# A change to a kernel

A Trainium2 kernel in Tile for eight cores. Each change is traced through the code before it is run; then its result is given, and at the end why.

## The inputs

From the reference program:

~~~python
kernel_name = 'mk_metaformer_d1_conv_nhwc128_321da1'
~~~

The reference program's inputs, by name, type and shape, before any split over the cores:

~~~text
x: bfloat16 [16, 128, 128, 128]
L0_conv_wq: bfloat16 [128, 128]
L0_conv_bq: bfloat16 [128]
L0_conv_wk: bfloat16 [128, 128]
L0_conv_bk: bfloat16 [128]
L0_conv_wv: bfloat16 [128, 128]
L0_conv_bv: bfloat16 [128]
L0_conv_wo: bfloat16 [128, 128]
L0_conv_bo: bfloat16 [128]
L0_conv_gamma: bfloat16 [128]
L0_conv_beta: bfloat16 [128]
L0_ffn_gate_w: bfloat16 [64, 128]
L0_ffn_gate_b: bfloat16 [64]
L0_ffn_weight1: bfloat16 [64, 129, 512]
L0_ffn_weight2: bfloat16 [64, 513, 128]
~~~

## The kernel

This version passes the check below.

~~~python
import numpy as np
from concourse import mybir, bass
from concourse.libnrt import PhysicalAddress
import concourse.replica_groups as rg
ALL = ("core_a", "core_b", "hbm")
P = 128
H = 128
W = 128
E = 64
F32 = mybir.dt.float32
BF = mybir.dt.bfloat16
I32 = mybir.dt.int32
U32 = mybir.dt.uint32
AF = mybir.ActivationFunctionType
OP = mybir.AluOpType
NT = 16384
NG = 16
GH = 8
def input_shard_spec():
    return {
        "x": (ALL, None, None, None),
        "L0_ffn_weight1": (ALL, None, None),
        "L0_ffn_weight2": (ALL, None, None),
    }
def _route(arm, r):
    dst = arm.logical - arm.logical % 8 + r
    ph = rg.logical_to_physical_core_id(dst, node_id_4=arm.node_id_4, trn_type="TRN2")
    pa = PhysicalAddress.from_phys(ph, node_id=arm.node_id_4)
    return pa.pnc, pa.rid, rg.get_dma_mask_from_physical(arm.pa.phys, ph)
def _mask_of(arm, src):
    base = arm.logical - arm.logical % 8
    a = rg.logical_to_physical_core_id(base + src, node_id_4=arm.node_id_4, trn_type="TRN2")
    b = rg.logical_to_physical_core_id(base, node_id_4=arm.node_id_4, trn_type="TRN2")
    return bin(rg.get_dma_mask_from_physical(a, b)).count("1")
def kernel(tc, ins, outs):
    nc = tc.nc
    x, out = ins["x"], outs[0]
    pid = nc.partition_id()
    v, s, g, te, sy = nc.vector, nc.scalar, nc.gpsimd, nc.tensor, nc.sync
    iota_np = np.tile(np.arange(128, dtype=np.float32), (128, 1))
    ident_np = np.eye(128, dtype=np.float32)
    hb = np.arange(128) // 16
    mask_np = np.where(hb[:, None] == hb[None, :], 0.0, -1e30).astype(np.float32)
    off_np = np.zeros((128, 64), np.float32)
    for q in range(8):
        off_np[:64, q * 8:q * 8 + 8] = 16 * q
        off_np[64:, q * 8:q * 8 + 8] = 16 * q + 8
    const_np = np.concatenate([iota_np, ident_np, mask_np, off_np], axis=1)
    const_d = nc.inline_tensor(const_np)
    from contextlib import ExitStack
    with ExitStack() as es:
        cp = es.enter_context(tc.sbuf_pool(name="const", bufs=1))
        big = es.enter_context(tc.sbuf_pool(name="big", bufs=1))
        wk = es.enter_context(tc.sbuf_pool(name="work", bufs=2))
        sm = es.enter_context(tc.sbuf_pool(name="small", bufs=4))
        dr = es.enter_context(tc.tile_pool(name="dram", bufs=1, space=bass.MemoryType.DRAM))
        pst = es.enter_context(tc.psum_pool(name="pst", bufs=2))
        pso = es.enter_context(tc.psum_pool(name="pso", bufs=2))
        psm = es.enter_context(tc.psum_pool(name="psm", bufs=1))
        X = [big.tile([P, H, W], BF, name=f"X{b}") for b in range(2)]
        xhp = es.enter_context(tc.sbuf_pool(name="xhp", bufs=2))
        XH = [xhp.tile([P, H, W], BF, name=f"XH{b}", tag="xh") for b in range(2)]
        tdram = dr.tile([2 * NT, W], BF, name="tdram")
        land = dr.tile([7, 4, P, 64 * W], BF, name="land")
        for c in range(8):
            sy.dma_start(out=X[0][:, 16 * c:16 * c + 16, :], in_=x[0, :, 16 * c:16 * c + 16, :])
        cst = cp.tile([P, 448], F32, name="cst")
        s.dma_start(out=cst[:], in_=const_d[:, :])
        iota, identf, hmask, offt = cst[:, 0:128], cst[:, 128:256], cst[:, 256:384], cst[:, 384:448]
        ident = cp.tile([P, P], BF, name="ident")
        v.tensor_copy(ident[:], identf)
        wall = cp.tile([P, 5, P], BF, name="wall")
        for i, n in enumerate(("wq", "wk", "wv", "wo")):
            s.dma_start(out=wall[:, i, :], in_=ins["L0_conv_" + n][:, :])
        gwn = cp.tile([E, W], BF, name="gwn")
        s.dma_start(out=gwn[:], in_=ins["L0_ffn_gate_w"][:, :])
        qk_b = cp.tile([1, 2, P], BF, name="qkb")
        s.dma_start(out=qk_b[:, 0, :], in_=ins["L0_conv_bq"][:].unsqueeze(0))
        s.dma_start(out=qk_b[:, 1, :], in_=ins["L0_conv_bk"][:].unsqueeze(0))
        gb = cp.tile([P, 2, W], BF, name="gb")
        s.dma_start(out=gb[:, 0, :], in_=ins["L0_conv_gamma"][:].partition_broadcast(P))
        s.dma_start(out=gb[:, 1, :], in_=ins["L0_conv_beta"][:].partition_broadcast(P))
        for c in range(8):
            sy.dma_start(out=X[1][:, 16 * c:16 * c + 16, :], in_=x[1, :, 16 * c:16 * c + 16, :])
        w1 = cp.tile([P, 8, 512], BF, name="w1")
        w2 = cp.tile([P, 8, 4, P], BF, name="w2")
        sy.dma_start(out=w1[:], in_=ins["L0_ffn_weight1"][:, 0:128, :].rearrange("e d h -> d e h"))
        sy.dma_start(out=w2[:], in_=ins["L0_ffn_weight2"][:, 0:512, :].rearrange("e (p j) o -> p e j o", j=4))
        b1n = cp.tile([8, 512], BF, name="b1n")
        b2n = cp.tile([8, P], BF, name="b2n")
        s.dma_start(out=b1n[:], in_=ins["L0_ffn_weight1"][:, 128, :])
        s.dma_start(out=b2n[:], in_=ins["L0_ffn_weight2"][:, 512, :])
        eps5 = cp.tile([P, 2], F32, name="eps5")
        v.memset(eps5[:, 0:1], 1e-6)
        v.memset(eps5[:, 1:2], 1e-5)
        wT = cp.tile([P, 3, P], BF, name="wT")
        for j, i in enumerate((0, 1, 3)):
            pt = pst.tile([P, 1024], BF, name="pt")
            te.transpose(pt[:, :P], wall[:, i, :], ident[:])
            v.tensor_copy(wT[:, j, :], pt[:, :P])
        gw2 = cp.tile([P, 2, P], BF, name="gw2")
        v.memset(gw2[:], 0)
        pt = pst.tile([P, 1024], BF, name="pt")
        te.transpose(pt[:, :E], gwn[:], ident[:E, :E])
        v.tensor_copy(gw2[:, 0, 0:E], pt[:, :E])
        v.tensor_copy(gw2[:, 1, E:2 * E], pt[:, :E])
        b1T = cp.tile([P, 8, 4], F32, name="b1T")
        b2T = cp.tile([P, 8], F32, name="b2T")
        pt = pst.tile([P, 1024], BF, name="pt")
        for j in range(4):
            te.transpose(pt[:, 8 * j:8 * j + 8], b1n[:].rearrange("e (p j) -> e j p", j=4)[:, j, :], ident[:8, :8])
        te.transpose(pt[:, 32:40], b2n[:], ident[:8, :8])
        v.tensor_copy(b1T[:].rearrange("p e j -> p j e"), pt[:, 0:32].rearrange("p (j e) -> p j e", j=4))
        v.tensor_copy(b2T[:], pt[:, 32:40])
        def stats(st, n, eps_col, tag):
            d = sm.tile([P, n], F32, name="d_" + tag)
            vv = sm.tile([P, n], F32, name="v_" + tag)
            rs = sm.tile([P, n], F32, name="r_" + tag)
            mn = sm.tile([P, n], F32, name="m_" + tag)
            v.tensor_tensor(d[:], st[:, :, 1], st[:, :, 4], OP.subtract)
            v.tensor_tensor(vv[:], st[:, :, 2], st[:, :, 5], OP.add)
            v.scalar_tensor_tensor(d[:], d[:], 32.0, d[:], OP.mult, OP.mult)
            v.tensor_tensor(vv[:], vv[:], d[:], OP.add)
            s.activation(rs[:], vv[:], AF.Ln, bias=eps5[:, eps_col:eps_col + 1], scale=1.0 / 128)
            s.activation(rs[:], rs[:], AF.Exp, scale=-0.5)
            v.tensor_tensor(mn[:], st[:, :, 1], st[:, :, 4], OP.add)
            v.tensor_scalar(mn[:], mn[:], 0.5, None, OP.mult)
            return mn, rs
        def normalise(dst, src, mn, rs, g0):
            for i in range(GH):
                v.tensor_scalar(dst[:, g0 + i, :], src[:, g0 + i, :], mn[:, i:i + 1], rs[:, i:i + 1], OP.subtract, OP.mult)
        a1o = cp.tile([P, 8, 16], BF, name="a1o")
        a2o = cp.tile([P, 8, 16], BF, name="a2o")
        pland = cp.tile([P, 7, 1024 + 16], BF, name="pland")
        g.memset(pland[:], 0)
        cand = []
        cc = es.enter_context(tc.collective(
            replica_groups=[list(range(8))],
            shared_outs=[land[:], a1o[:], a2o[:], pland[:]], sems=9))
        def send_half(b, hf):
            st = 2 * b + hf
            for arm in tc.SwitchCoreId([mybir.EngineType.Pool], n=128):
                r = arm.logical % 8
                if r == 0:
                    if st == 0:
                        cc.wait_entry_barrier(synchronizes=[land[:, 0]])
                    cc.wait_inc(cc.sems[st], sum(_mask_of(arm, k) for k in range(1, 8)), acquire=[land[:, st]])
                else:
                    pp, rid, m = _route(arm, 0)
                    cc.remote_dma(land[r - 1, st], X[b][:, 64 * hf:64 * hf + 64, :].rearrange("p h w -> p (h w)"),
                                  remote_sem=cc.sems[st], pid=pp, routing_id=rid, dma_engine_mask=m)
            with tc.If(pid == 0):
                sy.dma_start(out=out[b, :, 64 * hf:64 * hf + 64, :], in_=X[b][:, 64 * hf:64 * hf + 64, :])
                for k in range(1, 8):
                    sy.dma_start(out=out[2 * k + b, :, 64 * hf:64 * hf + 64, :].rearrange("c h w -> c (h w)"), in_=land[k - 1, st])
        for b in range(2):
            G = psm.tile([P, 512], F32, name="G")
            for gi in range(NG):
                g0 = gi * GH
                st = sm.tile([P, GH, 6], F32, name="st1")
                for i in range(GH):
                    v.bn_stats(st[:, i, :], X[b][:, g0 + i, :])
                mn, rs = stats(st, GH, 0, "a")
                normalise(XH[b], X[b], mn, rs, g0)
                g.tensor_tensor(X[b][:, g0:g0 + GH, :], X[b][:, g0:g0 + GH, :],
                                gb[:, 1, :].unsqueeze(1).broadcast_to([P, GH, W]), OP.add)
                pt = pst.tile([P, 1024], BF, name="pt")
                for i in range(GH):
                    te.transpose(pt[:, i * P:(i + 1) * P], XH[b][:, g0 + i, :], ident[:])
                xt = wk.tile([P, 1024], BF, name="xt")
                s.copy(xt[:], pt[:])
                for i in range(GH):
                    te.matmul(G[:, :P], lhsT=xt[:, i * P:(i + 1) * P], rhs=xt[:, i * P:(i + 1) * P],
                              start=(gi == 0 and i == 0), stop=(gi == NG - 1 and i == GH - 1))
            Gs = wk.tile([P, P], BF, name="Gs")
            v.tensor_copy(Gs[:], G[:, :P])
            sp = psm.tile([P, 512], F32, name="sp")
            te.matmul(sp[:, 0:P], lhsT=Gs[:], rhs=wT[:, 0, :], start=True, stop=True)
            T1 = wk.tile([P, P], BF, name="T1")
            v.tensor_copy(T1[:], sp[:, 0:P])
            bqs = sm.tile([1, P], BF, name="bqs")
            v.tensor_scalar(bqs[:], qk_b[:, 0, :], float(NT), None, OP.mult)
            sp = psm.tile([P, 512], F32, name="sp")
            te.matmul(sp[:, 0:P], lhsT=T1[:], rhs=wT[:, 1, :], start=True, stop=False)
            te.matmul(sp[:, 0:P], lhsT=bqs[:], rhs=qk_b[:, 1, :], start=False, stop=True)
            am = wk.tile([P, P], F32, name="am")
            v.tensor_tensor(am[:], sp[:, 0:P], hmask, OP.add)
            nm = sm.tile([P, 1], F32, name="nm")
            v.tensor_reduce(nm[:], am[:], mybir.AxisListType.X, OP.max)
            v.tensor_scalar(nm[:], nm[:], -1.0 / 128, None, OP.mult)
            A = wk.tile([P, P], F32, name="A")
            zz = sm.tile([P, 1], F32, name="zz")
            s.activation(A[:], am[:], AF.Exp, bias=nm[:], scale=1.0 / 128, accum_out=zz[:])
            v.reciprocal(zz[:], zz[:])
            Ab = wk.tile([P, P], BF, name="Ab")
            v.tensor_scalar(Ab[:], A[:], zz[:], None, OP.mult)
            sp = psm.tile([P, 512], F32, name="sp")
            te.matmul(sp[:, 0:P], lhsT=Ab[:], rhs=wT[:, 2, :], start=True, stop=True)
            U = wk.tile([P, P], BF, name="U")
            v.tensor_copy(U[:], sp[:, 0:P])
            sp = psm.tile([P, 512], F32, name="sp")
            te.matmul(sp[:, 0:P], lhsT=wall[:, 2, :], rhs=U[:], start=True, stop=True)
            MT = wk.tile([P, P], BF, name="MT")
            v.tensor_copy(MT[:], sp[:, 0:P])
            cd = big.tile([P, 136], F32, name=f"cand{b}")
            ci = big.tile([P, 64], U32, name=f"ci{b}")
            cand.append((cd, ci))
            tts = []
            for gi in range(NG):
                g0 = gi * GH
                po = pso.tile([P, 1024], F32, name="po")
                for n in range(2):
                    te.matmul(po[:, 512 * n:512 * n + 512], lhsT=MT[:],
                              rhs=XH[b][:, g0 + 4 * n:g0 + 4 * n + 4, :].rearrange("p h w -> p (h w)"), start=True, stop=True)
                st = sm.tile([P, GH, 6], F32, name="st2")
                for i in range(GH):
                    v.bn_stats(st[:, i, :], po[:, i * W:(i + 1) * W])
                mn, rs = stats(st, GH, 1, "b")
                u = wk.tile([P, GH, W], BF, name="u")
                for i in range(GH):
                    v.scalar_tensor_tensor(u[:, i, :], po[:, i * W:(i + 1) * W], rs[:, i:i + 1], gb[:, 0, :], OP.mult, OP.mult)
                v.tensor_tensor(X[b][:, g0:g0 + GH, :], X[b][:, g0:g0 + GH, :], u[:], OP.add)
                if gi % 8 == 7:
                    send_half(b, gi // 8)
                if gi % 2 == 1:
                    g.dma_start(out=tdram[b * NT:(b + 1) * NT, :].rearrange("(c h) w -> c h w", c=P)[:, g0 - 8:g0 + 8, :],
                                in_=X[b][:, g0 - 8:g0 + 8, :])
                st = sm.tile([P, GH, 6], F32, name="st3")
                for i in range(GH):
                    v.bn_stats(st[:, i, :], X[b][:, g0 + i, :])
                mn, rs = stats(st, GH, 1, "c")
                normalise(XH[b], X[b], mn, rs, g0)
                pt = pst.tile([P, 1024], BF, name="pt")
                for i in range(GH):
                    te.transpose(pt[:, i * P:(i + 1) * P], XH[b][:, g0 + i, :], ident[:])
                tt = wk.tile([P, 1024], BF, name="tt")
                s.copy(tt[:], pt[:])
                tts.append(tt)
                if gi % 2 == 0:
                    continue
                q = gi // 2
                L = pso.tile([P, 1024], F32, name="po")
                for n in range(2):
                    te.matmul(L[:, 512 * n:512 * n + 512], lhsT=gw2[:, 0, :], rhs=tts[-2][:, 512 * n:512 * n + 512], start=True, stop=False)
                    te.matmul(L[:, 512 * n:512 * n + 512], lhsT=gw2[:, 1, :], rhs=tts[-1][:, 512 * n:512 * n + 512], start=False, stop=True)
                v.max(cd[:, 8 * q:8 * q + 8], L[:])
                v.max_index(ci[:, 8 * q:8 * q + 8], cd[:, 8 * q:8 * q + 8], L[:])
                nq = sm.tile([P, 1], F32, name="nq")
                v.tensor_scalar(nq[:], cd[:, 8 * q:8 * q + 1], -1.0, None, OP.mult)
                ej = wk.tile([P, 1024], BF, name="ej")
                s.activation(ej[:], L[:], AF.Exp, bias=nq[:], accum_out=cd[:, 128 + q:129 + q])
            hi = sm.tile([P, 64], I32, name="hi")
            lo = sm.tile([P, 64], I32, name="lo")
            cii = ci[:].bitcast(I32)
            v.tensor_scalar(hi[:], cii, 127, 7, OP.bitwise_and, OP.logical_shift_left)
            v.tensor_scalar(lo[:], cii, 7, None, OP.logical_shift_right)
            hf = sm.tile([P, 64], F32, name="hf")
            lf = sm.tile([P, 64], F32, name="lf")
            v.tensor_copy(hf[:], hi[:])
            v.tensor_copy(lf[:], lo[:])
            v.scalar_tensor_tensor(hf[:], hf[:], float(b * NT), offt, OP.add, OP.add)
            v.tensor_tensor(cd[:, 64:128], hf[:], lf[:], OP.add)
        C = big.tile([P, 2, 136], F32, name="C")
        for b in range(2):
            for hf in range(2):
                g.dma_start(out=C[b * 64:b * 64 + 64, hf, :], in_=cand[b][0][hf * 64:hf * 64 + 64, :])
        fp = es.enter_context(tc.sbuf_pool(name="ffn", bufs=1))
        FB = xhp.tile([P, H, W], BF, name="FB", tag="xh")
        FBf = FB[:].rearrange("p h w -> p (h w)")
        fo = [0]
        def carve(n, dt):
            m = n if dt == BF else 2 * n
            a = FBf[:, fo[0]:fo[0] + m]
            fo[0] += m
            return a if dt == BF else a.bitcast(dt)
        Vc = fp.tile([P, 128], F32, name="Vc")
        v.tensor_copy(Vc[:].rearrange("p (a k) -> p a k", a=2), C[:, :, 0:64])
        v8 = fp.tile([P, 8], F32, name="v8")
        p8 = fp.tile([P, 8], U32, name="p8")
        v.max(v8[:], Vc[:])
        v.max_index(p8[:], v8[:], Vc[:])
        pf = fp.tile([P, 8], F32, name="pf")
        v.tensor_copy(pf[:], p8[:])
        tokc = fp.tile([P, 128], F32, name="tokc")
        v.tensor_copy(tokc[:].rearrange("p (a k) -> p a k", a=2), C[:, :, 64:128])
        tokf = fp.tile([P, 8], F32, name="tokf")
        for k in range(8):
            jk = sm.tile([P, 128], F32, name="jk")
            v.scalar_tensor_tensor(jk[:], iota, pf[:, k:k + 1], tokc[:], OP.is_equal, OP.mult, accum_out=tokf[:, k:k + 1])
        tokd = fp.tile([P, 8], U32, name="tokd")
        v.tensor_copy(tokd[:], tokf[:])
        gr = carve(1024, BF).rearrange("p (k w) -> p k w", k=8)
        for k in range(8):
            g.indirect_dma_start(out=gr[:, k, :], out_offset=None, in_=tdram[:, :],
                                 in_offset=bass.IndirectOffsetOnAxis(ap=tokd[:, k:k + 1], axis=0))
        n8 = fp.tile([P, 1], F32, name="n8")
        v.tensor_scalar(n8[:], v8[:, 0:1], -1.0, None, OP.mult)
        em = fp.tile([P, 2, 8], F32, name="em")
        s.activation(em[:], C[:, :, 0:64].rearrange("p a (q k) -> p a q k", k=8)[:, :, :, 0], AF.Exp, bias=n8[:])
        Z = fp.tile([P, 1], F32, name="Z")
        ej2 = fp.tile([P, 2, 8], F32, name="ej2")
        v.scalar_tensor_tensor(ej2[:], em[:], 1.0, C[:, :, 128:136], OP.mult, OP.mult, accum_out=Z[:])
        v.reciprocal(Z[:], Z[:])
        tv = fp.tile([P, 8], F32, name="tv")
        s.activation(tv[:], v8[:], AF.Exp, bias=n8[:])
        v.tensor_scalar(tv[:], tv[:], Z[:], None, OP.mult)
        tkb = carve(1024, F32).rearrange("p (k s) -> p k s", k=8)
        v.tensor_copy(tkb, tokf[:].unsqueeze(2).broadcast_to([P, 8, P]))
        ir = carve(1024, F32).rearrange("p (k s) -> p k s", k=8)
        pr = pso.tile([P, 1024], F32, name="po")
        for k in range(8):
            te.matmul(pr[:, k * P:(k + 1) * P], lhsT=tkb[:, k, :], rhs=identf, start=True, stop=True)
        s.copy(ir, pr[:].rearrange("p (k s) -> p k s", k=8))
        EQ = carve(8192, BF).rearrange("p (a k s) -> p a k s", a=8, k=8)
        for k in range(8):
            v.tensor_scalar(EQ[:, k, :, :], ir, tokf[:, k:k + 1], None, OP.is_equal)
        st = fp.tile([P, 8, 6], F32, name="stg")
        for k in range(8):
            v.bn_stats(st[:, k, :], gr[:, k, :])
        mn, rs = stats(st, 8, 1, "g")
        a8 = fp.tile([P, 8], F32, name="a8")
        v.tensor_tensor(a8[:], rs[:], tv[:], OP.mult)
        am8 = fp.tile([P, 8], F32, name="am8")
        bs = fp.tile([P, 1], F32, name="bs")
        v.scalar_tensor_tensor(am8[:], a8[:], 1.0, mn[:], OP.mult, OP.mult, accum_out=bs[:])
        acc = fp.tile([P, W], F32, name="acc")
        v.tensor_scalar(acc[:], gr[:, 0, :], a8[:, 0:1], bs[:], OP.mult, OP.subtract)
        for k in range(1, 8):
            v.scalar_tensor_tensor(acc[:], gr[:, k, :], a8[:, k:k + 1], acc[:], OP.mult, OP.add)
        pb = fp.tile([P, W], BF, name="pb")
        v.tensor_copy(pb[:], acc[:])
        pt = pst.tile([P, 1024], BF, name="pt")
        te.transpose(pt[:, :P], pb[:], ident[:])
        a1i = fp.tile([P, 8, 16], BF, name="a1i")
        a2i = fp.tile([P, 8, 16], BF, name="a2i")
        v.tensor_copy(a1i[:].rearrange("p s (b e) -> p b s e", b=2), pt[:, :P].rearrange("p (b s e) -> p b s e", b=2, s=8))
        inc = cc.remote_dma_broadcast_einops(a1o[:], a1i[:], remote_sem=cc.sems[7], rearrange="R P S F -> S P R F")
        cc.wait_inc(cc.sems[7], inc, acquire=[a1o[:]])
        ph = psm.tile([P, 512], F32, name="sp")
        for e in range(8):
            for j in range(4):
                te.matmul(ph[:, (e * 4 + j) * 16:(e * 4 + j) * 16 + 16],
                          lhsT=w1[:, e, :].rearrange("d (p j) -> d j p", j=4)[:, j, :],
                          rhs=a1o[:].rearrange("p r (b e) -> p r b e", b=2)[:, :, :, e], start=True, stop=True)
        hs = carve(512, F32).rearrange("p (k r) -> p k r", r=16)
        v.tensor_tensor(hs, ph[:].rearrange("p (k r) -> p k r", r=16),
                        b1T[:].rearrange("p e j -> p (e j)").unsqueeze(2).broadcast_to([P, 32, 16]), OP.add)
        hg = carve(512, BF).rearrange("p (k r) -> p k r", r=16)
        s.activation(hg, hs, AF.Gelu)
        py = psm.tile([P, 512], F32, name="sp")
        for e in range(8):
            for j in range(4):
                te.matmul(py[:, e * 16:e * 16 + 16], lhsT=w2[:, e, j, :], rhs=hg[:, e * 4 + j, :], start=(j == 0), stop=(j == 3))
        v.tensor_tensor(a2i[:].rearrange("p r (b e) -> p e r b", b=2), py[:, 0:128].rearrange("p (e r b) -> p e r b", e=8, r=8),
                        b2T[:].unsqueeze(2).unsqueeze(3).broadcast_to([P, 8, 8, 2]), OP.add)
        inc = cc.remote_dma_broadcast_einops(a2o[:], a2i[:], remote_sem=cc.sems[8], rearrange="R P S F -> S P R F")
        cc.wait_inc(cc.sems[8], inc, acquire=[a2o[:]])
        yp = fp.tile([P, P], BF, name="yp")
        v.tensor_copy(yp[:].rearrange("p (b s e) -> p b s e", b=2, s=8), a2o[:].rearrange("p s (b e) -> p b s e", b=2))
        pt = pst.tile([P, 1024], BF, name="pt")
        te.transpose(pt[:, :P], yp[:], ident[:])
        ys = fp.tile([P, P], F32, name="ys")
        v.tensor_copy(ys[:], pt[:, :P])
        Vk = carve(1024, BF).rearrange("p (k s) -> p k s", k=8)
        for k in range(8):
            v.tensor_scalar(Vk[:, k, :], ys[:], tv[:, k:k + 1], None, OP.mult)
        pf2 = pso.tile([P, 1024], F32, name="po")
        for k in range(8):
            for k2 in range(8):
                te.matmul(pf2[:, k * P:(k + 1) * P], lhsT=EQ[:, k2, k, :], rhs=Vk[:, k2, :], start=(k2 == 0), stop=(k2 == 7))
        fin = fp.tile([P, 1024 + 16], BF, name="fin")
        v.tensor_tensor(fin[:, 0:1024], pf2[:], gr.rearrange("p k w -> p (k w)"), OP.add)
        th = fp.tile([P, 2, 8], I32, name="th")
        v.tensor_scalar(th[:, 0, :], tokd[:].bitcast(I32), 7, None, OP.logical_shift_right)
        v.tensor_scalar(th[:, 1, :], tokd[:].bitcast(I32), 127, None, OP.bitwise_and)
        v.tensor_copy(fin[:, 1024:1040], th[:].rearrange("p a k -> p (a k)"))
        for arm in tc.SwitchCoreId([mybir.EngineType.Pool], n=128):
            r = arm.logical % 8
            if r == 0:
                cc.wait_inc(cc.sems[4], sum(_mask_of(arm, k) for k in range(1, 8)), acquire=[pland[:]])
            else:
                pp, rid, m = _route(arm, 0)
                cc.remote_dma(pland[:, r - 1, :], fin[:], remote_sem=cc.sems[4], pid=pp, routing_id=rid, dma_engine_mask=m)
        idx = fp.tile([P, 8, 8], U32, name="idx")
        v.tensor_copy(idx[:, 0, :], tokd[:])
        for k in range(1, 8):
            ihl = sm.tile([P, 8], F32, name="ihl")
            v.tensor_scalar(ihl[:], pland[:, k - 1, 1024:1032], 128.0, float(k * 2 * NT), OP.mult, OP.add)
            v.tensor_tensor(idx[:, k, :], ihl[:], pland[:, k - 1, 1032:1040], OP.add)
        orows = out[:, :, :, :].rearrange("b c h w -> (b c h) w")
        with tc.If(pid == 0):
            for k in range(8):
                src = fin[:, 0:1024] if k == 0 else pland[:, k - 1, 0:1024]
                for j in range(8):
                    g.indirect_dma_start(out=orows, out_offset=bass.IndirectOffsetOnAxis(ap=idx[:, k, j:j + 1], axis=0),
                                         in_=src[:, j * W:(j + 1) * W], in_offset=None)
~~~

## The check

Each version is built for the chip and then run in the instruction-level simulator with its race detector on. The run must end, and the outputs must be finite and agree with the reference within bounds. A version can fail by a data race, a semaphore race, a deadlock, NaN or inf, wrong values, a read of memory that it has not written, or a refusal by the build. The simulator fills memory that was never written with NaN and refuses most reads of bytes that still belong to an earlier tile. Tile gives a tile its slot at its first write; tiles of one tag take their slots in the order in which the code first writes them, while other ready work may be reordered; a deadlock over slots is found when the kernel is built.

## Change 1, to the kernel above

~~~diff
--- before.py
+++ after.py
@@ -52,11 +52,12 @@
         cp = es.enter_context(tc.sbuf_pool(name="const", bufs=1))
         big = es.enter_context(tc.sbuf_pool(name="big", bufs=1))
         wk = es.enter_context(tc.sbuf_pool(name="work", bufs=2))
-        sm = es.enter_context(tc.sbuf_pool(name="small", bufs=4))
+        w1p = es.enter_context(tc.sbuf_pool(name="work1", bufs=1))
+        sm = es.enter_context(tc.sbuf_pool(name="small", bufs=2))
         dr = es.enter_context(tc.tile_pool(name="dram", bufs=1, space=bass.MemoryType.DRAM))
         pst = es.enter_context(tc.psum_pool(name="pst", bufs=2))
-        pso = es.enter_context(tc.psum_pool(name="pso", bufs=2))
-        psm = es.enter_context(tc.psum_pool(name="psm", bufs=1))
+        psq = es.enter_context(tc.psum_pool(name="psq", bufs=4))
+        psm = es.enter_context(tc.psum_pool(name="psm", bufs=2))
         X = [big.tile([P, H, W], BF, name=f"X{b}") for b in range(2)]
         xhp = es.enter_context(tc.sbuf_pool(name="xhp", bufs=2))
         XH = [xhp.tile([P, H, W], BF, name=f"XH{b}", tag="xh") for b in range(2)]
@@ -64,6 +65,7 @@
         land = dr.tile([7, 4, P, 64 * W], BF, name="land")
         for c in range(8):
             sy.dma_start(out=X[0][:, 16 * c:16 * c + 16, :], in_=x[0, :, 16 * c:16 * c + 16, :])
+        s.preload_act_table_set("natural_log_exp_and_others")
         cst = cp.tile([P, 448], F32, name="cst")
         s.dma_start(out=cst[:], in_=const_d[:, :])
         iota, identf, hmask, offt = cst[:, 0:128], cst[:, 128:256], cst[:, 256:384], cst[:, 384:448]
@@ -82,17 +84,10 @@
         s.dma_start(out=gb[:, 1, :], in_=ins["L0_conv_beta"][:].partition_broadcast(P))
         for c in range(8):
             sy.dma_start(out=X[1][:, 16 * c:16 * c + 16, :], in_=x[1, :, 16 * c:16 * c + 16, :])
-        w1 = cp.tile([P, 8, 512], BF, name="w1")
-        w2 = cp.tile([P, 8, 4, P], BF, name="w2")
-        sy.dma_start(out=w1[:], in_=ins["L0_ffn_weight1"][:, 0:128, :].rearrange("e d h -> d e h"))
-        sy.dma_start(out=w2[:], in_=ins["L0_ffn_weight2"][:, 0:512, :].rearrange("e (p j) o -> p e j o", j=4))
         b1n = cp.tile([8, 512], BF, name="b1n")
         b2n = cp.tile([8, P], BF, name="b2n")
         s.dma_start(out=b1n[:], in_=ins["L0_ffn_weight1"][:, 128, :])
         s.dma_start(out=b2n[:], in_=ins["L0_ffn_weight2"][:, 512, :])
-        eps5 = cp.tile([P, 2], F32, name="eps5")
-        v.memset(eps5[:, 0:1], 1e-6)
-        v.memset(eps5[:, 1:2], 1e-5)
         wT = cp.tile([P, 3, P], BF, name="wT")
         for j, i in enumerate((0, 1, 3)):
             pt = pst.tile([P, 1024], BF, name="pt")
@@ -100,8 +95,13 @@
             v.tensor_copy(wT[:, j, :], pt[:, :P])
         gw2 = cp.tile([P, 2, P], BF, name="gw2")
         v.memset(gw2[:], 0)
+        gmn = cp.tile([E, 1], F32, name="gmn")
+        v.tensor_reduce(gmn[:], gwn[:], mybir.AxisListType.X, OP.add)
+        v.tensor_scalar(gmn[:], gmn[:], 1.0 / 128, None, OP.mult)
+        gwc = cp.tile([E, W], BF, name="gwc")
+        v.tensor_scalar(gwc[:], gwn[:], gmn[:], None, OP.subtract)
         pt = pst.tile([P, 1024], BF, name="pt")
-        te.transpose(pt[:, :E], gwn[:], ident[:E, :E])
+        te.transpose(pt[:, :E], gwc[:], ident[:E, :E])
         v.tensor_copy(gw2[:, 0, 0:E], pt[:, :E])
         v.tensor_copy(gw2[:, 1, E:2 * E], pt[:, :E])
         b1T = cp.tile([P, 8, 4], F32, name="b1T")
@@ -112,7 +112,7 @@
         te.transpose(pt[:, 32:40], b2n[:], ident[:8, :8])
         v.tensor_copy(b1T[:].rearrange("p e j -> p j e"), pt[:, 0:32].rearrange("p (j e) -> p j e", j=4))
         v.tensor_copy(b2T[:], pt[:, 32:40])
-        def stats(st, n, eps_col, tag):
+        def stats(st, n, eps, tag):
             d = sm.tile([P, n], F32, name="d_" + tag)
             vv = sm.tile([P, n], F32, name="v_" + tag)
             rs = sm.tile([P, n], F32, name="r_" + tag)
@@ -121,14 +121,11 @@
             v.tensor_tensor(vv[:], st[:, :, 2], st[:, :, 5], OP.add)
             v.scalar_tensor_tensor(d[:], d[:], 32.0, d[:], OP.mult, OP.mult)
             v.tensor_tensor(vv[:], vv[:], d[:], OP.add)
-            s.activation(rs[:], vv[:], AF.Ln, bias=eps5[:, eps_col:eps_col + 1], scale=1.0 / 128)
+            s.activation(rs[:], vv[:], AF.Ln, bias=epsc[:, eps:eps + 1], scale=1.0 / 128)
             s.activation(rs[:], rs[:], AF.Exp, scale=-0.5)
             v.tensor_tensor(mn[:], st[:, :, 1], st[:, :, 4], OP.add)
-            v.tensor_scalar(mn[:], mn[:], 0.5, None, OP.mult)
+            v.scalar_tensor_tensor(mn[:], mn[:], -0.5, rs[:], OP.mult, OP.mult)
             return mn, rs
-        def normalise(dst, src, mn, rs, g0):
-            for i in range(GH):
-                v.tensor_scalar(dst[:, g0 + i, :], src[:, g0 + i, :], mn[:, i:i + 1], rs[:, i:i + 1], OP.subtract, OP.mult)
         a1o = cp.tile([P, 8, 16], BF, name="a1o")
         a2o = cp.tile([P, 8, 16], BF, name="a2o")
         pland = cp.tile([P, 7, 1024 + 16], BF, name="pland")
@@ -153,102 +150,192 @@
                 sy.dma_start(out=out[b, :, 64 * hf:64 * hf + 64, :], in_=X[b][:, 64 * hf:64 * hf + 64, :])
                 for k in range(1, 8):
                     sy.dma_start(out=out[2 * k + b, :, 64 * hf:64 * hf + 64, :].rearrange("c h w -> c (h w)"), in_=land[k - 1, st])
-        for b in range(2):
-            G = psm.tile([P, 512], F32, name="G")
-            for gi in range(NG):
-                g0 = gi * GH
-                st = sm.tile([P, GH, 6], F32, name="st1")
-                for i in range(GH):
-                    v.bn_stats(st[:, i, :], X[b][:, g0 + i, :])
-                mn, rs = stats(st, GH, 0, "a")
-                normalise(XH[b], X[b], mn, rs, g0)
-                g.tensor_tensor(X[b][:, g0:g0 + GH, :], X[b][:, g0:g0 + GH, :],
-                                gb[:, 1, :].unsqueeze(1).broadcast_to([P, GH, W]), OP.add)
-                pt = pst.tile([P, 1024], BF, name="pt")
-                for i in range(GH):
-                    te.transpose(pt[:, i * P:(i + 1) * P], XH[b][:, g0 + i, :], ident[:])
-                xt = wk.tile([P, 1024], BF, name="xt")
-                s.copy(xt[:], pt[:])
-                for i in range(GH):
-                    te.matmul(G[:, :P], lhsT=xt[:, i * P:(i + 1) * P], rhs=xt[:, i * P:(i + 1) * P],
-                              start=(gi == 0 and i == 0), stop=(gi == NG - 1 and i == GH - 1))
-            Gs = wk.tile([P, P], BF, name="Gs")
+        epsc = cp.tile([P, 2], F32, name="epsc")
+        v.memset(epsc[:, 0:1], 1e-6)
+        v.memset(epsc[:, 1:2], 1e-5)
+        onec = cp.tile([P, 1], BF, name="onec")
+        v.memset(onec[:], 1.0)
+        sel = cp.tile([P, 16, 16], BF, name="sel")
+        v.memset(sel[:], 0)
+        for i in range(16):
+            v.memset(sel[:, i, i:i + 1], 1.0 / 128)
+        spread = cp.tile([16, 8, P], BF, name="spread")
+        for i in range(8):
+            v.tensor_copy(spread[:, i, 0:64], ident[0:16, i:i + 1].broadcast_to([16, 64]))
+            v.tensor_copy(spread[:, i, 64:128], ident[0:16, i + 8:i + 9].broadcast_to([16, 64]))
+        def stage1(b):
+            G = psm.tile([P, 512], F32, name="G", tag="st")
+            for gb_ in range(4):
+                h0 = gb_ * 32
+                st = sm.tile([P, 32, 6], F32, name="st1")
+                for i in range(32):
+                    v.bn_stats(st[:, i, :], X[b][:, h0 + i, :])
+                mn, rs = stats(st, 32, 0, "a")
+                for i in range(32):
+                    s.activation(XH[b][:, h0 + i, :], X[b][:, h0 + i, :], AF.Identity, bias=mn[:, i:i + 1], scale=rs[:, i:i + 1])
+                g.tensor_tensor(X[b][:, h0:h0 + 32, :], X[b][:, h0:h0 + 32, :],
+                                gb[:, 1, :].unsqueeze(1).broadcast_to([P, 32, W]), OP.add)
+                for k in range(4):
+                    g0 = h0 + 8 * k
+                    pt = pst.tile([P, 1024], BF, name="pt")
+                    for i in range(8):
+                        te.transpose(pt[:, i * P:(i + 1) * P], XH[b][:, g0 + i, :], ident[:])
+                    xt = wk.tile([P, 1024], BF, name="xt")
+                    if k % 4 == 3:
+                        s.copy(xt[:], pt[:])
+                    else:
+                        v.tensor_copy(xt[:], pt[:])
+                    for i in range(8):
+                        te.matmul(G[:, :P], lhsT=xt[:, i * P:(i + 1) * P], rhs=xt[:, i * P:(i + 1) * P],
+                                  start=(g0 + i == 0), stop=(g0 + i == H - 1))
+            return G
+        def attn(G):
+            Gs = w1p.tile([P, P], BF, name="Gs")
             v.tensor_copy(Gs[:], G[:, :P])
-            sp = psm.tile([P, 512], F32, name="sp")
+            sp = psm.tile([P, 512], F32, name="sp", tag="st")
             te.matmul(sp[:, 0:P], lhsT=Gs[:], rhs=wT[:, 0, :], start=True, stop=True)
-            T1 = wk.tile([P, P], BF, name="T1")
+            T1 = w1p.tile([P, P], BF, name="T1")
             v.tensor_copy(T1[:], sp[:, 0:P])
             bqs = sm.tile([1, P], BF, name="bqs")
             v.tensor_scalar(bqs[:], qk_b[:, 0, :], float(NT), None, OP.mult)
-            sp = psm.tile([P, 512], F32, name="sp")
+            sp = psm.tile([P, 512], F32, name="sp", tag="st")
             te.matmul(sp[:, 0:P], lhsT=T1[:], rhs=wT[:, 1, :], start=True, stop=False)
             te.matmul(sp[:, 0:P], lhsT=bqs[:], rhs=qk_b[:, 1, :], start=False, stop=True)
-            am = wk.tile([P, P], F32, name="am")
+            am = w1p.tile([P, P], F32, name="am")
             v.tensor_tensor(am[:], sp[:, 0:P], hmask, OP.add)
             nm = sm.tile([P, 1], F32, name="nm")
             v.tensor_reduce(nm[:], am[:], mybir.AxisListType.X, OP.max)
             v.tensor_scalar(nm[:], nm[:], -1.0 / 128, None, OP.mult)
-            A = wk.tile([P, P], F32, name="A")
+            A = w1p.tile([P, P], F32, name="A")
             zz = sm.tile([P, 1], F32, name="zz")
             s.activation(A[:], am[:], AF.Exp, bias=nm[:], scale=1.0 / 128, accum_out=zz[:])
             v.reciprocal(zz[:], zz[:])
-            Ab = wk.tile([P, P], BF, name="Ab")
+            Ab = w1p.tile([P, P], BF, name="Ab")
             v.tensor_scalar(Ab[:], A[:], zz[:], None, OP.mult)
-            sp = psm.tile([P, 512], F32, name="sp")
+            sp = psm.tile([P, 512], F32, name="sp", tag="st")
             te.matmul(sp[:, 0:P], lhsT=Ab[:], rhs=wT[:, 2, :], start=True, stop=True)
-            U = wk.tile([P, P], BF, name="U")
+            U = w1p.tile([P, P], BF, name="U")
             v.tensor_copy(U[:], sp[:, 0:P])
-            sp = psm.tile([P, 512], F32, name="sp")
+            sp = psm.tile([P, 512], F32, name="sp", tag="st")
             te.matmul(sp[:, 0:P], lhsT=wall[:, 2, :], rhs=U[:], start=True, stop=True)
             MT = wk.tile([P, P], BF, name="MT")
             v.tensor_copy(MT[:], sp[:, 0:P])
+            return MT
+        def stage2(b, MT):
             cd = big.tile([P, 136], F32, name=f"cand{b}")
             ci = big.tile([P, 64], U32, name=f"ci{b}")
             cand.append((cd, ci))
-            tts = []
-            for gi in range(NG):
-                g0 = gi * GH
-                po = pso.tile([P, 1024], F32, name="po")
+            sq, rs2, u, tt, sqt, rhl, SL = {}, {}, {}, {}, {}, {}, {}
+            def p0a(i):
+                sq[i] = wk.tile([P, 16, P], BF, name="sq")
+                for n in range(4):
+                    po = psq.tile([P, 512], F32, name="mm")
+                    for k in range(4):
+                        te.matmul(po[:, k * P:(k + 1) * P], lhsT=XH[b][:, 16 * i + 4 * n + k, :], rhs=MT[:], start=True, stop=True)
+                    s.activation(sq[i][:, 4 * n:4 * n + 4, :].rearrange("p h c -> p (h c)"), po[:], AF.Square, scale=float(128 ** -0.5))
+            def p2a(i):
+                tt[i] = wk.tile([P, 16, P], BF, name="tt")
+                sqt[i] = wk.tile([P, 16, P], BF, name="sqt", tag="sq")
                 for n in range(2):
-                    te.matmul(po[:, 512 * n:512 * n + 512], lhsT=MT[:],
-                              rhs=XH[b][:, g0 + 4 * n:g0 + 4 * n + 4, :].rearrange("p h w -> p (h w)"), start=True, stop=True)
-                st = sm.tile([P, GH, 6], F32, name="st2")
-                for i in range(GH):
-                    v.bn_stats(st[:, i, :], po[:, i * W:(i + 1) * W])
-                mn, rs = stats(st, GH, 1, "b")
-                u = wk.tile([P, GH, W], BF, name="u")
-                for i in range(GH):
-                    v.scalar_tensor_tensor(u[:, i, :], po[:, i * W:(i + 1) * W], rs[:, i:i + 1], gb[:, 0, :], OP.mult, OP.mult)
-                v.tensor_tensor(X[b][:, g0:g0 + GH, :], X[b][:, g0:g0 + GH, :], u[:], OP.add)
-                if gi % 8 == 7:
-                    send_half(b, gi // 8)
-                if gi % 2 == 1:
-                    g.dma_start(out=tdram[b * NT:(b + 1) * NT, :].rearrange("(c h) w -> c h w", c=P)[:, g0 - 8:g0 + 8, :],
-                                in_=X[b][:, g0 - 8:g0 + 8, :])
-                st = sm.tile([P, GH, 6], F32, name="st3")
-                for i in range(GH):
-                    v.bn_stats(st[:, i, :], X[b][:, g0 + i, :])
-                mn, rs = stats(st, GH, 1, "c")
-                normalise(XH[b], X[b], mn, rs, g0)
-                pt = pst.tile([P, 1024], BF, name="pt")
-                for i in range(GH):
-                    te.transpose(pt[:, i * P:(i + 1) * P], XH[b][:, g0 + i, :], ident[:])
-                tt = wk.tile([P, 1024], BF, name="tt")
-                s.copy(tt[:], pt[:])
-                tts.append(tt)
-                if gi % 2 == 0:
-                    continue
-                q = gi // 2
-                L = pso.tile([P, 1024], F32, name="po")
+                    pt = pst.tile([P, 1024], BF, name="pt")
+                    for k in range(8):
+                        te.transpose(pt[:, k * P:(k + 1) * P], X[b][:, 16 * i + 8 * n + k, :], ident[:])
+                    dst = tt[i][:, 8 * n:8 * n + 8, :].rearrange("p h c -> p (h c)")
+                    v.tensor_copy(dst, pt[:])
+                    s.activation(sqt[i][:, 8 * n:8 * n + 8, :].rearrange("p h c -> p (h c)"), dst, AF.Square)
+            def p0b(i):
+                ss = psm.tile([P, 512], F32, name="ss", tag="st")
+                for k in range(16):
+                    te.matmul(ss[:, k:k + 1], lhsT=sq[i][:, k, :], rhs=onec[:], start=True, stop=True)
+                rs2[i] = sm.tile([P, 16], F32, name="rs2")
+                s.activation(rs2[i][:], ss[:, 0:16], AF.Ln, bias=epsc[:, 1:2])
+                s.activation(rs2[i][:], rs2[i][:], AF.Exp, scale=-0.5)
+            def p3(i):
+                SL[i] = w1p.tile([P, 1024], F32, name="SL")
                 for n in range(2):
-                    te.matmul(L[:, 512 * n:512 * n + 512], lhsT=gw2[:, 0, :], rhs=tts[-2][:, 512 * n:512 * n + 512], start=True, stop=False)
-                    te.matmul(L[:, 512 * n:512 * n + 512], lhsT=gw2[:, 1, :], rhs=tts[-1][:, 512 * n:512 * n + 512], start=False, stop=True)
-                v.max(cd[:, 8 * q:8 * q + 8], L[:])
-                v.max_index(ci[:, 8 * q:8 * q + 8], cd[:, 8 * q:8 * q + 8], L[:])
+                    L = psq.tile([P, 512], F32, name="mm")
+                    for hf in range(2):
+                        te.matmul(L[:], lhsT=gw2[:, hf, :], rhs=tt[i][:, 8 * hf + 4 * n:8 * hf + 4 * n + 4, :].rearrange("p h c -> p (h c)"),
+                                  start=(hf == 0), stop=(hf == 1))
+                    R = psq.tile([P, 512], F32, name="mm")
+                    for k in range(4):
+                        for z in range(2):
+                            te.matmul(R[:, k * P:(k + 1) * P], lhsT=spread[:, 4 * n + k, :], rhs=rhl[i][:, z, :], start=(z == 0), stop=(z == 1))
+                    Rs = w1p.tile([P, 512], F32, name="Rs")
+                    s.copy(Rs[:], R[:])
+                    v.tensor_tensor(SL[i][:, 512 * n:512 * n + 512], L[:], Rs[:], OP.mult)
+                v.max(cd[:, 8 * i:8 * i + 8], SL[i][:])
+                v.max_index(ci[:, 8 * i:8 * i + 8], cd[:, 8 * i:8 * i + 8], SL[i][:])
+            def p1(i):
+                u[i] = w1p.tile([P, 16, W], BF, name="u")
+                for n in range(4):
+                    po = psq.tile([P, 512], F32, name="mm")
+                    te.matmul(po[:], lhsT=MT[:], rhs=XH[b][:, 16 * i + 4 * n:16 * i + 4 * n + 4, :].rearrange("p h w -> p (h w)"), start=True, stop=True)
+                    for k in range(4):
+                        s.activation(u[i][:, 4 * n + k, :], po[:, k * P:(k + 1) * P], AF.Copy, scale=rs2[i][:, 4 * n + k:4 * n + k + 1])
+            def p2b(i):
+                S = psm.tile([P, 512], F32, name="S3", tag="st")
+                for z, src in enumerate((tt[i], sqt[i])):
+                    for k in range(16):
+                        te.matmul(S[0:16, z * P:(z + 1) * P], lhsT=sel[:, k, :], rhs=src[:, k, :], start=(k == 0), stop=(k == 15))
+                m3 = sm.tile([16, 2, P], F32, name="m3")
+                v.tensor_copy(m3[:], S[0:16, 0:2 * P].rearrange("p (z c) -> p z c", z=2))
+                q3 = sm.tile([16, P], F32, name="q3")
+                v.tensor_tensor(q3[:], m3[:, 0, :], m3[:, 0, :], OP.mult)
+                v.tensor_tensor(q3[:], m3[:, 1, :], q3[:], OP.subtract)
+                v.tensor_scalar(q3[:], q3[:], 0.0, None, OP.max)
+                s.activation(q3[:], q3[:], AF.Ln, bias=epsc[0:16, 1:2])
+                s.activation(q3[:], q3[:], AF.Exp, scale=-0.5)
+                rhl[i] = sm.tile([16, 2, P], BF, name="rhl")
+                v.tensor_copy(rhl[i][:, 0, :], q3[:])
+                v.tensor_tensor(rhl[i][:, 1, :], q3[:], rhl[i][:, 0, :], OP.subtract)
+            def ex(i):
                 nq = sm.tile([P, 1], F32, name="nq")
-                v.tensor_scalar(nq[:], cd[:, 8 * q:8 * q + 1], -1.0, None, OP.mult)
-                ej = wk.tile([P, 1024], BF, name="ej")
-                s.activation(ej[:], L[:], AF.Exp, bias=nq[:], accum_out=cd[:, 128 + q:129 + q])
+                v.tensor_scalar(nq[:], cd[:, 8 * i:8 * i + 1], -1.0, None, OP.mult)
+                ej = w1p.tile([P, 1024], BF, name="ej")
+                s.activation(ej[:], SL[i][:], AF.Exp, bias=nq[:], accum_out=cd[:, 128 + i:129 + i])
+            def p1b(i):
+                xs = X[b][:, 16 * i:16 * i + 16, :]
+                v.tensor_tensor(u[i][:], u[i][:], gb[:, 0, :].unsqueeze(1).broadcast_to([P, 16, W]), OP.mult)
+                v.tensor_tensor(xs, xs, u[i][:], OP.add)
+                g.dma_start(out=tdram[b * NT:(b + 1) * NT, :].rearrange("(c h) w -> c h w", c=P)[:, 16 * i:16 * i + 16, :], in_=xs)
+                if i % 4 == 3:
+                    send_half(b, i // 4)
+            for it in range(10):
+                if it < 8:
+                    p0a(it)
+                if 0 <= it - 1 < 8:
+                    p2a(it - 1)
+                if it < 8:
+                    p0b(it)
+                if 0 <= it - 2 < 8:
+                    p3(it - 2)
+                if it < 8:
+                    p1(it)
+                if 0 <= it - 1 < 8:
+                    p2b(it - 1)
+                if 0 <= it - 2 < 8:
+                    ex(it - 2)
+                if it < 8:
+                    p1b(it)
+        for b in range(2):
+            G = stage1(b)
+            MT = attn(G)
+            if b == 1:
+                FB = xhp.tile([P, H, W], BF, name="FB", tag="xh")
+                FBf = FB[:].rearrange("p h w -> p (h w)")
+                fo = [0]
+                def carve(n, dt):
+                    m = n if dt == BF else 2 * n
+                    a = FBf[:, fo[0]:fo[0] + m]
+                    fo[0] += m
+                    return a if dt == BF else a.bitcast(dt)
+                w1 = carve(4096, BF).rearrange("p (e h) -> p e h", e=8)
+                w2 = carve(4096, BF).rearrange("p (e j o) -> p e j o", e=8, j=4)
+                s.dma_start(out=w1, in_=ins["L0_ffn_weight1"][:, 0:128, :].rearrange("e d h -> d e h"))
+                s.dma_start(out=w2, in_=ins["L0_ffn_weight2"][:, 0:512, :].rearrange("e (p j) o -> p e j o", j=4))
+            stage2(b, MT)
+            cd, ci = cand[b]
             hi = sm.tile([P, 64], I32, name="hi")
             lo = sm.tile([P, 64], I32, name="lo")
             cii = ci[:].bitcast(I32)
@@ -265,14 +352,6 @@
             for hf in range(2):
                 g.dma_start(out=C[b * 64:b * 64 + 64, hf, :], in_=cand[b][0][hf * 64:hf * 64 + 64, :])
         fp = es.enter_context(tc.sbuf_pool(name="ffn", bufs=1))
-        FB = xhp.tile([P, H, W], BF, name="FB", tag="xh")
-        FBf = FB[:].rearrange("p h w -> p (h w)")
-        fo = [0]
-        def carve(n, dt):
-            m = n if dt == BF else 2 * n
-            a = FBf[:, fo[0]:fo[0] + m]
-            fo[0] += m
-            return a if dt == BF else a.bitcast(dt)
         Vc = fp.tile([P, 128], F32, name="Vc")
         v.tensor_copy(Vc[:].rearrange("p (a k) -> p a k", a=2), C[:, :, 0:64])
         v8 = fp.tile([P, 8], F32, name="v8")
@@ -307,11 +386,13 @@
         tkb = carve(1024, F32).rearrange("p (k s) -> p k s", k=8)
         v.tensor_copy(tkb, tokf[:].unsqueeze(2).broadcast_to([P, 8, P]))
         ir = carve(1024, F32).rearrange("p (k s) -> p k s", k=8)
-        pr = pso.tile([P, 1024], F32, name="po")
-        for k in range(8):
-            te.matmul(pr[:, k * P:(k + 1) * P], lhsT=tkb[:, k, :], rhs=identf, start=True, stop=True)
-        s.copy(ir, pr[:].rearrange("p (k s) -> p k s", k=8))
-        EQ = carve(8192, BF).rearrange("p (a k s) -> p a k s", a=8, k=8)
+        for k2 in range(2):
+            pr = psq.tile([P, 512], F32, name="mm")
+            for k in range(4):
+                te.matmul(pr[:, k * P:(k + 1) * P], lhsT=tkb[:, 4 * k2 + k, :], rhs=identf, start=True, stop=True)
+            s.copy(ir[:, 4 * k2:4 * k2 + 4, :], pr[:].rearrange("p (k s) -> p k s", k=4))
+        FB2 = xhp.tile([P, H, W], BF, name="FB2", tag="xh")
+        EQ = FB2[:].rearrange("p h w -> p (h w)")[:, 0:8192].rearrange("p (a k s) -> p a k s", a=8, k=8)
         for k in range(8):
             v.tensor_scalar(EQ[:, k, :, :], ir, tokf[:, k:k + 1], None, OP.is_equal)
         st = fp.tile([P, 8, 6], F32, name="stg")
@@ -322,9 +403,9 @@
         v.tensor_tensor(a8[:], rs[:], tv[:], OP.mult)
         am8 = fp.tile([P, 8], F32, name="am8")
         bs = fp.tile([P, 1], F32, name="bs")
-        v.scalar_tensor_tensor(am8[:], a8[:], 1.0, mn[:], OP.mult, OP.mult, accum_out=bs[:])
+        v.scalar_tensor_tensor(am8[:], mn[:], 1.0, tv[:], OP.mult, OP.mult, accum_out=bs[:])
         acc = fp.tile([P, W], F32, name="acc")
-        v.tensor_scalar(acc[:], gr[:, 0, :], a8[:, 0:1], bs[:], OP.mult, OP.subtract)
+        v.tensor_scalar(acc[:], gr[:, 0, :], a8[:, 0:1], bs[:], OP.mult, OP.add)
         for k in range(1, 8):
             v.scalar_tensor_tensor(acc[:], gr[:, k, :], a8[:, k:k + 1], acc[:], OP.mult, OP.add)
         pb = fp.tile([P, W], BF, name="pb")
@@ -336,7 +417,7 @@
         v.tensor_copy(a1i[:].rearrange("p s (b e) -> p b s e", b=2), pt[:, :P].rearrange("p (b s e) -> p b s e", b=2, s=8))
         inc = cc.remote_dma_broadcast_einops(a1o[:], a1i[:], remote_sem=cc.sems[7], rearrange="R P S F -> S P R F")
         cc.wait_inc(cc.sems[7], inc, acquire=[a1o[:]])
-        ph = psm.tile([P, 512], F32, name="sp")
+        ph = psm.tile([P, 512], F32, name="sp", tag="st")
         for e in range(8):
             for j in range(4):
                 te.matmul(ph[:, (e * 4 + j) * 16:(e * 4 + j) * 16 + 16],
@@ -347,7 +428,7 @@
                         b1T[:].rearrange("p e j -> p (e j)").unsqueeze(2).broadcast_to([P, 32, 16]), OP.add)
         hg = carve(512, BF).rearrange("p (k r) -> p k r", r=16)
         s.activation(hg, hs, AF.Gelu)
-        py = psm.tile([P, 512], F32, name="sp")
+        py = psm.tile([P, 512], F32, name="sp", tag="st")
         for e in range(8):
             for j in range(4):
                 te.matmul(py[:, e * 16:e * 16 + 16], lhsT=w2[:, e, j, :], rhs=hg[:, e * 4 + j, :], start=(j == 0), stop=(j == 3))
@@ -364,12 +445,13 @@
         Vk = carve(1024, BF).rearrange("p (k s) -> p k s", k=8)
         for k in range(8):
             v.tensor_scalar(Vk[:, k, :], ys[:], tv[:, k:k + 1], None, OP.mult)
-        pf2 = pso.tile([P, 1024], F32, name="po")
-        for k in range(8):
-            for k2 in range(8):
-                te.matmul(pf2[:, k * P:(k + 1) * P], lhsT=EQ[:, k2, k, :], rhs=Vk[:, k2, :], start=(k2 == 0), stop=(k2 == 7))
         fin = fp.tile([P, 1024 + 16], BF, name="fin")
-        v.tensor_tensor(fin[:, 0:1024], pf2[:], gr.rearrange("p k w -> p (k w)"), OP.add)
+        for n in range(2):
+            pf2 = psq.tile([P, 512], F32, name="mm")
+            for k in range(4):
+                for k2 in range(8):
+                    te.matmul(pf2[:, k * P:(k + 1) * P], lhsT=EQ[:, k2, 4 * n + k, :], rhs=Vk[:, k2, :], start=(k2 == 0), stop=(k2 == 7))
+            v.tensor_tensor(fin[:, 512 * n:512 * n + 512], pf2[:], gr[:, 4 * n:4 * n + 4, :].rearrange("p k w -> p (k w)"), OP.add)
         th = fp.tile([P, 2, 8], I32, name="th")
         v.tensor_scalar(th[:, 0, :], tokd[:].bitcast(I32), 7, None, OP.logical_shift_right)
         v.tensor_scalar(th[:, 1, :], tokd[:].bitcast(I32), 127, None, OP.bitwise_and)
@@ -392,5 +474,7 @@
             for k in range(8):
                 src = fin[:, 0:1024] if k == 0 else pland[:, k - 1, 0:1024]
                 for j in range(8):
-                    g.indirect_dma_start(out=orows, out_offset=bass.IndirectOffsetOnAxis(ap=idx[:, k, j:j + 1], axis=0),
+                    q = g.indirect_dma_start(out=orows, out_offset=bass.IndirectOffsetOnAxis(ap=idx[:, k, j:j + 1], axis=0),
                                          in_=src[:, j * W:(j + 1) * W], in_offset=None)
+                    tc.declare_no_dep(q.ins, group="scatter", reason="rows of distinct tokens or equal bytes")
+                    tc.add_to_no_dep_group("scatter", q.ins)
~~~

### Trace

1. The hunks in order.
   - Pools: `w1p` (bufs 1) is added, `sm` goes from 4 to 2, `pso` becomes `psq` (4 one-bank slots), `psm` has 2 slots.
   - An activation-table preload is added.
   - `w1`, `w2` and `eps5` leave `const`.
   - The gate weights are centred (`gwc`).
   - `stats` returns `-mean*rs`; `normalise` is dropped.
   - New constants: `epsc`, `onec`, `sel`, `spread`.
   - `stage1`, `attn` and `stage2` replace the loop, with a skewed pipeline over tags `sq`, `tt`, `SL`, `u`, `st`, `mm`.
   - `FB` moves into the loop, and `FB2` holds `EQ`.
   - The sign of `bs` changes, `pr` and `pf2` are split, and the scatters join a no-dep group.

2. PSUM. `pst` has 2 slots of 1024 bf16, 2 KiB each, so 2 banks. `psq` [P,512] F32 takes 4 banks. In `psm` every tile (`G`, `sp`, `ss`, `S3`, `ph`, `py`) carries `tag="st"`, so 2 banks. The sum is 8, the count the Trainium skill's PSUM page gives. It fits exactly.

3. SBUF, in bytes per partition.
   - X and xhp: 131072.
   - const: 25312 (pland 14560, spread 2048, cst 1792, wall 1280, b1n 1024, the rest smaller).
   - wk: (2048+256+4096+4096)*2 = 20992.
   - w1p: 2048+4096+2048+4096+2048 = 14336.
   - sm: 5440*2 = 10880.
   - cand, ci, C: 2688.
   - ffn: 6144.
   - Total: 211424, against about 208 KiB.

   The same sum for the old text gives 211744 (const 38816, sm 3008*4), so the new layout is smaller than one that built.

4. Does the `xh` tag deadlock? First writes run XH0, XH1, FB, FB2. FB is written by the `w1` DMA after `attn(G)` for b=1, and takes XH0's slot. The last readers of XH0 are `p0a(7)` and `p1(7)` of `stage2(0)`, earlier in the code. FB2 waits for XH1, whose last reader is in `stage2(1)`, before the `EQ` writes. No cycle.

5. Carve offsets: w1 0-4096, w2 to 8192, gr to 9216, tkb to 11264, ir to 13312, hs to 14336, hg to 14848, Vk to 15872, of 16384. EQ takes 8192 of FB2. In bounds, and each piece is written before it is read.

6. Can the shared `sq` tag, 2 slots, stick? The write order is sq0, sq1, sqt0, sq2, sqt1. sqt0 needs sq0 released by `p0b(0)`, in the previous trip. sq2 needs sq1 released by `p0b(1)`, before it. Middle trip 5: sq5, sqt4, `p0b(5)`, `p2b(4)`; trip 6 then finds both free. Trip 8 writes only sqt7. Closed.

7. `tt`, 2 slots: tt[i] is written in trip i+1, read by `p2b(i)` there and by `p3(i)` in trip i+2. In trip 3, tt2 needs tt0, released by `p3(0)` in trip 2. `rhl` has the same span and 2 slots. `SL` (1 slot) is written by `p3` and last read by `ex` in the same trip; `u` runs from `p1` to `p1b`; `Rs` is consumed before its next copy. `mm` needs at most L and R together. `G` holds one `st` slot until `Gs`, and each `sp` uses the other or the freed one. No hold-and-wait.

8. Does `p2a(it-1)` read updated X? `p1b(it-1)` ran one trip earlier, so yes. X is not written again for that block. `send_half(b, i // 4)` at i=3 comes after rows 0-63 are updated, at i=7 after rows 64-127. The tdram DMA covers the same 16 rows. Semaphores 0-3 are used as before: st = 2b+hf is unchanged.

9. Accumulation groups in one bank: `S3` finishes its z=0 group (16 matmuls) before z=1 starts. `R` finishes each k pair before the next. A later start clears written bits, not data, per the Trainium skill's PSUM page, so finished columns survive. `ss` uses single-matmul groups.

10. Mathematics of the first norm. `mn = -0.5*(m1+m2)*rs`, and Identity gives `rs*x + mn`: correct. For the conv norm, `p0a` yields [w, c] per row; Square with scale 128^-0.5 gives x²/128; `ss` column k sums over w into [c,1]. The mean is not subtracted, but XH is centred along w and MT mixes only channels, so the mean is zero up to rounding. Epsilon 1e-5 is column 1. `u*gamma` is added onto X + beta.

11. Gate norm. `sel[:, k, :]` puts the mean of row k on partition k; 1/128 is exact in bf16. `m3` gives the mean and the mean square, clamped at 0 before Ln with 1e-5, so no NaN. `spread` column m picks row i for m<64 and i+8 for m≥64, matching the L column n*512+k*128+c with h = 8*hf+4n+k, which is what the `hi`, `lo`, `offt` decoding expects. Centred weights remove the mean term. The hi/lo bf16 split keeps the scale near fp32. bf16 squares average over 128 terms, leaving roughly 1e-4 relative in the variance. Raw bf16 X avoids the former rounding of XH, so top-8 choices should not get worse.

12. Final combination: `bs = sum(mn*tv)` is already negative and scaled by rs, and OP.add replaces subtract. Consistent. `pr` and `pf2` halves index 4*k2+k and 4*n+k, with the same columns as before.

13. Legality. `tensor_tensor(SL, L, Rs)` has one PSUM input. GpSimd touches only SBUF. PSUM outputs are F32, apart from the bf16 transposes. Copy takes a per-partition scale pointer, and the ScalarE page allows pointers for scale. `epsc` is written before the first `stats` call. The preload sits on ScalarE and writes no tile; Square in that set is not spelt out, but the page says a load is placed where needed.

14. Scatter: does removing order make a race? All 64 run on the Pool queue, and the first waits for the bulk writes to `out`, so later ones issue after that wait. Among themselves, rows of different k are different batches. A token chosen by two experts repeats a row, but `pf2` sums the same matches in the same order and `gr` is the same row, so the bytes are equal. The two calls naming group "scatter" declare exactly this. How the detector treats that declaration is not shown.

15. Forecast: slots, banks, bytes and indices close. The riskiest new access is the unordered scatter, closed by `tc.declare_no_dep(q.ins, group="scatter", ...)` together with equal bytes. Next is the one-pass variance, closed by the clamp and epsilon. A pass is expected, with a data race as the residual risk.

Verdict before the run: it passes the check (chance of passing: 77 in 100).

### Result

The version failed with a data race.

~~~text
concourse.bass_interp.WorkerRaceCondition: Worker process crashed during simulation: 1 (exit code 1)
Worker 1 raised bass_rust.RaceCondition: Single-core race (core 0)
WRITE(out) without proper synchronization with prior op WRITE(out) that updates DMASW4_88 to 64, but this WRITE only waited on DMASW4_88 >= 48. Both are SDMA packets (numbered per (queue, engine) ring, over the whole run, in the order their producers registered them): prior is packet #28 on SWDGE queue 0 (qPoolDynamic) engine 11; current is packet #29 on SWDGE queue 0 (qPoolDynamic) engine 13: different SDMA engines of one queue, and nothing but a waited semaphore orders packets across engines. Remedy: wait the earlier DMA's semaphore before issuing the later one, or keep every packet of one d [cut]
Prior Instruction I-5441 :  PL DMACopy wait:S[DVE_88]>=718 out=[dt.bfloat16@out_set:[[128, 262144], [1, 128]]] in=[dt.bfloat16@fin_5213_set:[[1040, 128], [1, 128]], dt.uint32@idx_5415_set:[[64, 128], [1, 1]], R[Pool_last_index_5439]] queue=qPoolDynamic mode=Copy oob_is_err=True cce_op=AluOpType.bypass single_packet=False ant_dge_precooked=False  update:S[DMASW4_88]+=16 layer=timed_kernel
Current Instruction I-5444 :  PL DMACopy wait:S[DMASW5_88]>=48 out=[dt.bfloat16@out_set:[[128, 262144], [1, 128]]] in=[dt.bfloat16@fin_5213_set+128:[[1040, 128], [1, 128]], dt.uint32@idx_5415_set+1:[[64, 128], [1, 1]], R[Pool_last_index_5442]] queue=qPoolDynamic mode=Copy oob_is_err=True cce_op=AluOpType.bypass single_packet=False ant_dge_precooked=False  update:S[DMASW5_88]+=16 layer=timed_kernel
Prior Instruction Traceback:
File "kernel.py", line 477, in kernel
q = g.indirect_dma_start
~~~

## Trying a fix

I-5441 and I-5444 read `fin` at offsets 0 and 128 and `idx` at 0 and 1: the scatters k=0, j=0 and j=1. Two experts of one batch can choose the same token, at different ranks too, so the two DMAs can write one row of `out`. The prior raises DMASW4_88 to 64; the current has only reached DMASW4_88 >= 48, and itself waits on DMASW5_88 >= 48. Their packets run on engines 11 and 13, which nothing orders. The remedy text is cut. `tc.declare_no_dep(...)` and `tc.add_to_no_dep_group(...)` removed the wait; equal bytes do not supply it. A repair can order the scatters that may share a row. Only these two lines exempt a DMA, so dropping them lets Tile again wait for each earlier scatter before the next.

~~~diff
--- before.py
+++ after.py
@@ -477,4 +477,2 @@
                     q = g.indirect_dma_start(out=orows, out_offset=bass.IndirectOffsetOnAxis(ap=idx[:, k, j:j + 1], axis=0),
                                          in_=src[:, j * W:(j + 1) * W], in_offset=None)
-                    tc.declare_no_dep(q.ins, group="scatter", reason="rows of distinct tokens or equal bytes")
-                    tc.add_to_no_dep_group("scatter", q.ins)
~~~

Without the exemption, each scatter to `out` depends on the one before it, as in the version that passed, so packets on different engines are separated by a waited completion count. No tile, slot or byte is added. The race was met in the last block, after most of core 0's work had run, so earlier slots and ordering are largely confirmed. What it may have hidden is a value error from the new one-pass variances or changed top-8 choices, since outputs had not been compared. Chance of passing: 86 in 100.

The patched version passed the check.

The pass confirms that the race came from the dropped order; the patched version was not run on a chip. The patch cures the fault but orders more than needed: scatters of different k write different batches and now wait for each other too. It takes back the two lines that the last hunk of change 1 added behind each scatter and leaves the rest of the change in place. Rows repeated within one scatter remain, and the DMA skill page asks for unique indices there, though here the copies carry equal bytes.

## Why change 1 failed

The rule, from the message and the DMA skill page: only a waited semaphore orders packets on different SDMA engines, so overlapping writes without one race. Before the change, Tile's write-after-write dependencies on `out` protected the same `g.indirect_dma_start`.

By the code, repeated rows carry equal bytes, so either order leaves the same row on a chip (not run). The failure is the detector's report, not a wrong value. The message prints all 262144 rows of `out` as the pattern of both scatters and names no row, so it does not show which row these two shared in the run.

The trace in hindsight. Step 14 went wrong. It saw that "A token chosen by two experts repeats a row", then let equal bytes and the declaration close the question, though it admitted "How the detector treats that declaration is not shown". Step 15 called the access "closed by `tc.declare_no_dep(q.ins, group="scatter", ...)`", which is the line that removes the order. The check names a data race as a failure and makes no exception for equal values.

Step 14's "the first waits for the bulk writes to `out`" is not shown by the message: the printed I-5441 has only `wait:S[DVE_88]>=718`, and the bulk copies are not mentioned. The patched version does not settle it either, since it passes with the declaration gone. The byte total in step 3 recounts to 211424.

To carry over. When a change declares indirect scatters free of dependencies, check that the index tile cannot name one row twice across those DMAs. Equal bytes do not stop the detector from reporting the unordered writes.
